# A change to a kernel

A Trainium2 kernel in Tile. Each change is traced through the code before it is run; then its result is given, and at the end why.

## The inputs

From the reference program:

~~~python
kernel_name = 'mk_xattn_ffn_d1_seqx_r4_1a9166'
~~~

The reference program's inputs, by name, type and shape:

~~~text
x: float32 [16, 100, 256]
ctx_768: float32 [16, 361, 192]
L0_xattn_Wq: float32 [256, 1024]
L0_xattn_Wkv: float32 [192, 2048]
L0_xattn_Wproj: float32 [1024, 256]
L0_xattn_bproj: float32 [256]
L0_ffn_router_w: float32 [7, 256]
L0_ffn_routing_bias: float32 [7]
L0_ffn_sw1: float32 [704, 256]
L0_ffn_sw2: float32 [256, 704]
L0_ffn_sw3: float32 [704, 256]
L0_ffn_ew1: float32 [7, 704, 256]
L0_ffn_ew2: float32 [7, 256, 704]
L0_ffn_ew3: float32 [7, 704, 256]
~~~

## The kernel

This version passes the check below.

~~~python
from collections import deque
from contextlib import ExitStack
import concourse.bass as bass
import concourse.tile as tile
from concourse import mybir
from concourse._compat import with_exitstack
from concourse.bass import ds, ts
from concourse.masks import make_identity
PE = mybir.EngineType.PE
ACT = mybir.EngineType.Activation
DVE = mybir.EngineType.DVE
F32 = mybir.dt.float32
I32 = mybir.dt.int32
U32 = mybir.dt.uint32
AF = mybir.ActivationFunctionType
ALU = mybir.AluOpType
AX = mybir.AxisListType
PSUM = bass.MemoryType.PSUM
B, LQ, C = 16, 100, 256
LKV, CTX = 361, 192
H, DK = 16, 64
I, E = 704, 7
P = 128
N = B * LQ
NT = (N + P - 1) // P
LAST = N - (NT - 1) * P
NR = 3
NJ, JC = 3, 121
LP = NJ * JC
NCH = H * DK // P
NI = I // P
HALF = I - NI * P
GROUPS = ((0, 1, 2), (3, 4, 5), (6, 7, 8), (9, 10, 11, 12))
NS = (N - E) // P + E
IA = 3 * P
IB = I - IA
WE = 2 * 2 * I + (NI + 1) * C
QG = 2
HG = 8
EPS = 1e-5
@with_exitstack
def xattn_moe(
    ctx: ExitStack,
    tc: tile.TileContext,
    x: bass.AP,
    ctxT: bass.AP,
    wq: bass.AP,
    wk: bass.AP,
    wv: bass.AP,
    wproj: bass.AP,
    bproj: bass.AP,
    rwT: bass.AP,
    rbias: bass.AP,
    w13: bass.AP,
    w2: bass.AP,
    wex: bass.AP,
    out: bass.AP,
):
    nc = tc.nc
    def rows(t):
        return P if t < NT - 1 else LAST
    const = ctx.enter_context(tc.tile_pool(name="const", bufs=1))
    small = ctx.enter_context(tc.tile_pool(name="small", bufs=2))
    dram = ctx.enter_context(tc.tile_pool(name="dram", bufs=1, space=bass.MemoryType.DRAM))
    acc = const.tile([P, NT, C], F32, name="acc")
    xT = const.tile([P, 2, NT * P], F32, name="xT")
    coef = const.tile([P, NT], F32, name="coef")
    ident = const.tile([P, P], F32, name="ident")
    power = const.tile([P, 4], F32, name="power")
    rank = const.tile([P, E], F32, name="rank")
    rw_sb = const.tile([P, 2, E], F32, name="rw_sb")
    rb_sb = const.tile([P, E], F32, name="rb_sb")
    bp_sb = const.tile([P, C], F32, name="bp_sb")
    onehot = const.tile([P, NT + 1, E], F32, name="onehot")
    below = const.tile([P, P], F32, name="below")
    ones = const.tile([P, P], F32, name="ones")
    steps128 = const.tile([P, NT], F32, name="steps128")
    slot_no = const.tile([1, NS], F32, name="slot_no")
    tri = const.tile([P, E, E], F32, name="tri")
    entry = const.tile([P, NT, 2], I32, name="entry")
    slots = const.tile([P, NS, 2], I32, name="slots")
    empty = const.tile([P, NS, 2], I32, name="empty")
    place = const.tile([P, NT], U32, name="place")
    w_at = const.tile([1, NS], I32, name="w_at")
    w13_sb = const.tile([P, 2, 2 * I], F32, name="w13_sb")
    w2_sb = const.tile([P, NI + 1, C], F32, name="w2_sb")
    xn_d = dram.tile([N, C], F32, name="xn_d")
    base_d = dram.tile([N, C], F32, name="base_d")
    slots_d = dram.tile([NS * P, 2], I32, name="slots_d")
    ps = None
    def banks():
        return ps.tile([P, 2, 512], F32, tag="two", name="two")
    def bank():
        if in_attention:
            return banks()[:, 0, :]
        return ps.tile([P, 512], F32, tag="mm", name="mm", bufs=4)
    in_attention = True
    nc.gpsimd.memset(acc[LAST:, NT - 1, :], 0.0)
    def load_x(g):
        full = [t for t in g if t < NT - 1]
        t0, n = full[0], len(full)
        nc.sync.dma_start(
            acc[:, t0 : t0 + n, :],
            x[t0 * P : (t0 + n) * P, :].rearrange("(t p) c -> p t c", p=P),
        )
        if g[-1] == NT - 1:
            nc.sync.dma_start(acc[:LAST, NT - 1, :], x[(NT - 1) * P :, :])
    make_identity(nc, ident)
    nc.gpsimd.memset(power, -0.5)
    for e in range(E):
        nc.gpsimd.memset(rank[:, e : e + 1], float(E - e))
        nc.gpsimd.memset(tri[:, e, :], 0.0)
        if e:
            nc.gpsimd.memset(tri[:, e, :e], 1.0)
    for j in range(NT):
        nc.gpsimd.memset(steps128[:, j : j + 1], float(j * P))
    for j in range(NS):
        nc.gpsimd.memset(slot_no[:, j : j + 1], float(j))
    nc.gpsimd.memset(ones, 1.0)
    nc.gpsimd.memset(below, 1.0)
    nc.gpsimd.affine_select(below, below, [[1, P]], ALU.is_gt, 0.0, base=0, channel_multiplier=-1)
    nc.gpsimd.iota(entry[:, :, 0:1], [[P, NT], [0, 1]], base=0, channel_multiplier=1)
    nc.gpsimd.memset(empty[:, :, 0:1], N)
    nc.gpsimd.memset(empty[:, :, 1:2], 0)
    nc.gpsimd.memset(onehot[:, NT, :], 0.0)
    def layer_norm(tiles, keep=False):
        n = len(tiles)
        mv = small.tile([P, 4, 2], F32, name="mv")
        rstd = small.tile([P, 4], F32, name="rstd")
        xns = []
        def normalise():
            for i, t in enumerate(tiles):
                st = small.tile([P, 6], F32, name="st")
                nc.vector.bn_stats(st, acc[:, t, :])
                nc.vector.bn_aggr(mv[:, i, :], st)
            nc.vector.tensor_scalar(rstd[:, :n], mv[:, :n, 1], EPS, None, ALU.add)
            nc.gpsimd.tensor_tensor(rstd[:, :n], rstd[:, :n], power[:, :n], ALU.pow)
            for i, t in enumerate(tiles):
                xn = small.tile([P, C], F32, name="xn", bufs=4)
                nc.vector.tensor_scalar(
                    xn, acc[:, t, :], mv[:, i, 0:1], rstd[:, i : i + 1], ALU.subtract, ALU.mult
                )
                if keep:
                    nc.sync.dma_start(xn_d[t * P : t * P + rows(t), :], xn[: rows(t), :])
                else:
                    nc.gpsimd.tensor_tensor(acc[:, t, :], acc[:, t, :], bp_sb, ALU.add)
                xns.append(xn)
        def turn():
            for i in range(0, n, 2):
                tr = bank()
                m = min(2, n - i)
                for o in range(m):
                    for k in range(2):
                        nc.tensor.transpose(
                            tr[:, ds((k * m + o) * P, P)], xns[i + o][:, ts(k, P)], ident
                        )
                nc.scalar.copy(
                    xT[:, :, ds(tiles[i] * P, m * P)],
                    tr[:, : 2 * m * P].rearrange("p (k n) -> p k n", k=2),
                )
        return normalise, turn
    def load_shared():
        nc.sync.dma_start(w13_sb, w13.rearrange("(k p) i -> p k i", p=P))
        nc.sync.dma_start(w2_sb[:, :NI, :], w2[: NI * P].rearrange("(i p) c -> p i c", p=P))
        nc.sync.dma_start(w2_sb[P - HALF :, NI, :], w2[NI * P :])
    def router(tiles):
        t0, n = tiles[0], len(tiles)
        lp = bank()[:, : 4 * E].rearrange("p (t e) -> p t e", e=E)
        for i, t in enumerate(tiles):
            for k in range(2):
                nc.tensor.matmul(
                    lp[:, i, :], xT[:, k, ts(t, P)], rw_sb[:, k, :], start=(k == 0), stop=(k == 1)
                )
        def over_experts(a):
            return a[:, :n].unsqueeze(2).to_broadcast([P, n, E])
        lg = small.tile([P, 4, E], F32, name="lg")
        pr = small.tile([P, 4, E], F32, name="pr")
        eq = small.tile([P, 4, E], F32, name="eq")
        sat = small.tile([P, 4, E], F32, name="sat")
        top = small.tile([P, 4], F32, name="top")
        tw = small.tile([P, 4], F32, name="tw")
        bias = rb_sb.unsqueeze(1).to_broadcast([P, n, E])
        nc.vector.tensor_tensor(lg[:, :n], lp[:, :n], bias, ALU.add)
        nc.vector.tensor_scalar(lg[:, :n], lg[:, :n], -50.0, 50.0, ALU.max, ALU.min)
        nc.scalar.activation(pr[:, :n], lg[:, :n], AF.Exp, scale=-1.0)
        nc.vector.tensor_scalar(pr[:, :n], pr[:, :n], 1.0, None, ALU.add)
        nc.vector.reciprocal(pr[:, :n], pr[:, :n])
        nc.vector.tensor_reduce(top[:, :n], pr[:, :n], AX.X, ALU.max)
        nc.vector.tensor_tensor(eq[:, :n], pr[:, :n], over_experts(top), ALU.is_equal)
        nc.vector.tensor_scalar(sat[:, :n], lg[:, :n], 6.0, None, ALU.is_gt)
        nc.vector.tensor_tensor(sat[:, :n], sat[:, :n], eq[:, :n], ALU.mult)
        lmax = small.tile([P, 4], F32, name="lmax")
        nc.vector.tensor_reduce(lmax[:, :n], lg[:, :n], AX.X, ALU.max)
        nc.vector.tensor_tensor(eq[:, :n], lg[:, :n], over_experts(lmax), ALU.is_equal)
        nc.vector.tensor_tensor(eq[:, :n], eq[:, :n], sat[:, :n], ALU.max)
        nc.vector.tensor_tensor(
            eq[:, :n], eq[:, :n], rank.unsqueeze(1).to_broadcast([P, n, E]), ALU.mult
        )
        nc.vector.tensor_reduce(lmax[:, :n], eq[:, :n], AX.X, ALU.max)
        nc.vector.tensor_tensor(
            onehot[:, t0 : t0 + n, :], eq[:, :n], over_experts(lmax), ALU.is_equal
        )
        if tiles[-1] == NT - 1:
            nc.vector.memset(onehot[LAST:, NT - 1, :], 0.0)
        nc.vector.tensor_scalar(top[:, :n], top[:, :n], 1e-8, 1.0 - 1e-8, ALU.max, ALU.min)
        nc.vector.tensor_scalar(tw[:, :n], top[:, :n], 0.5, 1e-8, ALU.add, ALU.add)
        nc.vector.tensor_scalar(tw[:, :n], tw[:, :n], 0.5, 2.0, ALU.max, ALU.min)
        nc.vector.reciprocal(tw[:, :n], tw[:, :n])
        nc.vector.tensor_scalar(coef[:, t0 : t0 + n], tw[:, :n], 0.5, None, ALU.mult)
        nc.vector.tensor_tensor(
            entry.bitcast(F32)[:, t0 : t0 + n, 1], top[:, :n], tw[:, :n], ALU.mult
        )
    def sort_tokens():
        rp = bank()[:, : (NT + 1) * E].rearrange("p (t e) -> p t e", e=E)
        nc.tensor.matmul(rp, below, onehot, start=True, stop=False)
        for t in range(NT):
            nc.tensor.matmul(
                rp[:, t + 1 :, :],
                ones,
                onehot[:, t : t + 1, :].to_broadcast([P, NT - t, E]),
                start=False,
                stop=(t == NT - 1),
            )
        before = small.tile([P, NT + 1, E], F32, name="before", bufs=1)
        nc.vector.tensor_copy(before, rp)
        over = small.tile([P, E, NT], F32, name="over", bufs=1)
        nc.vector.tensor_tensor(
            over,
            before[:, NT, :].unsqueeze(2).to_broadcast([P, E, NT]),
            steps128.unsqueeze(1).to_broadcast([P, E, NT]),
            ALU.is_gt,
        )
        tiles_of = small.tile([P, E], F32, name="tiles_of", bufs=1)
        nc.vector.tensor_reduce(tiles_of, over, AX.X, ALU.add)
        low = small.tile([P, E, E], F32, name="low", bufs=1)
        nc.vector.tensor_tensor(low, tri, tiles_of.unsqueeze(1).to_broadcast([P, E, E]), ALU.mult)
        first = small.tile([P, E], F32, name="first", bufs=1)
        nc.vector.tensor_reduce(first, low, AX.X, ALU.add)
        at = small.tile([P, E], F32, name="at_e", bufs=1)
        nc.vector.tensor_scalar(at, first, float(P), None, ALU.mult)
        pos = small.tile([P, NT, E], F32, name="pos", bufs=1)
        nc.vector.tensor_tensor(
            pos, before[:, :NT, :], at.unsqueeze(1).to_broadcast([P, NT, E]), ALU.add
        )
        nc.vector.tensor_tensor(pos, pos, onehot[:, :NT, :], ALU.mult)
        posf = small.tile([P, NT], F32, name="posf", bufs=1)
        nc.vector.tensor_reduce(posf, pos, AX.X, ALU.add)
        nc.vector.tensor_copy(place, posf)
        for t in range(NT):
            r = rows(t)
            nc.gpsimd.indirect_dma_start(
                out=slots_d,
                out_offset=bass.IndirectOffsetOnAxis(ap=place[:r, t : t + 1], axis=0),
                in_=entry[:r, t, :],
                in_offset=None,
            )
        nc.sync.dma_start(slots, slots_d.rearrange("(k p) two -> p k two", p=P))
        past = small.tile([1, NS, E - 1], F32, name="past", bufs=1)
        nc.vector.tensor_tensor(
            past,
            slot_no.unsqueeze(2).to_broadcast([1, NS, E - 1]),
            first[:1, 1:].unsqueeze(1).to_broadcast([1, NS, E - 1]),
            ALU.is_ge,
        )
        exp = small.tile([1, NS], F32, name="exp", bufs=1)
        nc.vector.tensor_reduce(exp, past, AX.X, ALU.add)
        nc.vector.tensor_scalar(exp, exp, float(WE), None, ALU.mult)
        nc.vector.tensor_copy(w_at, exp)
    with ExitStack() as attn:
        attn.enter_context(tc.manual_schedule(engines={PE, ACT, DVE}))
        ps = attn.enter_context(tc.tile_pool(name="ps_a", bufs=4, space=PSUM))
        aw = attn.enter_context(tc.tile_pool(name="aw", bufs=1))
        ap2 = attn.enter_context(tc.tile_pool(name="ap2", bufs=2))
        NU = NCH // 2
        wq_sb = aw.tile([P, NU, 2, 2 * P], F32, name="wq_sb")
        wk_sb = aw.tile([P, NU, NR, P], F32, name="wk_sb")
        wv_sb = aw.tile([P, NR, 512], F32, name="wv_sb")
        wp_sb = aw.tile([P, NCH, C], F32, name="wp_sb")
        def load_ctx(b):
            cT = ap2.tile([P, NR, LP], F32, name="cT")
            nc.sync.dma_start(cT, ctxT[b].rearrange("p (k n) -> p k n", k=NR))
            return cT
        wq_r = wq.rearrange("p (u k m) -> p u k m", u=NU, k=2)
        wk_r = wk.rearrange("p (u k m) -> p u k m", u=NU, k=NR)
        cTs = {0: load_ctx(0)}
        for u in range(0, NU, 2):
            nc.sync.dma_start(wk_sb[:, u : u + 2], wk_r[:, u : u + 2])
        load_x(GROUPS[0])
        nc.sync.dma_start(wv_sb, wv.rearrange("p (k m) -> p k m", k=NR))
        for u in range(0, NU, 2):
            nc.sync.dma_start(wq_sb[:, u : u + 2], wq_r[:, u : u + 2])
        nc.sync.dma_start(bp_sb, bproj.to_broadcast([P, C]))
        cTs[1] = load_ctx(1)
        for g in GROUPS[1:]:
            load_x(g)
        nc.sync.dma_start(wp_sb, wproj.rearrange("(m p) c -> p m c", p=P))
        nc.sync.dma_start(rb_sb, rbias.to_broadcast([P, E]))
        nc.sync.dma_start(rw_sb, rwT.rearrange("(k p) e -> p k e", p=P))
        nc.sync.dma_start(slots_d.rearrange("(k p) two -> p k two", p=P), empty)
        load_shared()
        NA = 2 * HG
        ats = []
        for i in range(NA):
            at = aw.tile([LQ, LP], F32, name=f"at{i}")
            nc.gpsimd.memset(at[:, LKV:], 0.0)
            ats.append(at)
        qTs, kTs, vs, resTs = {}, {}, {}, {}
        def q_units(g):
            qT = ap2.tile([P, NCH, QG * LQ], F32, name="qT")
            qTs[g] = qT
            def unit(u):
                pq = banks()[:, :, : QG * LQ]
                for o in range(2):
                    for k in range(2):
                        nc.tensor.matmul(
                            pq[:, o, :],
                            wq_sb[:, u, k, ts(o, P)],
                            xT[:, k, ts(g, QG * LQ)],
                            start=(k == 0),
                            stop=(k == 1),
                        )
                nc.vector.tensor_scalar(
                    qT[:, 2 * u : 2 * u + 2, :], pq, DK**-0.5, None, ALU.mult
                )
            return [lambda u=u: unit(u) for u in range(NU)]
        def pair(operands, height, width):
            to = banks()
            for k in range(NR):
                for o in range(2):
                    nc.tensor.matmul(
                        to[:height, o, :width],
                        *operands(o, k),
                        start=(k == 0),
                        stop=(k == NR - 1),
                    )
            return to
        def key_pairs(b):
            cT = cTs[b]
            kT = ap2.tile([P, NCH, LKV], F32, name="kT")
            kTs[b] = kT
            def keys(u):
                def operands(o, k):
                    r = ts(o, P // 2)
                    return wk_sb[r, u, k, :], cT[r, k, :LKV]
                to = pair(operands, P, LKV)
                def put():
                    if u % 2:
                        nc.vector.tensor_copy(kT[:, 2 * u : 2 * u + 2, :], to[:, :, :LKV])
                    else:
                        nc.scalar.copy(kT[:, 2 * u, :], to[:, 0, :LKV])
                        nc.vector.tensor_copy(kT[:, 2 * u + 1, :], to[:, 1, :LKV])
                return put
            return [lambda u=u: keys(u) for u in range(NU)]
        def value_pairs(b):
            cT = cTs.pop(b)
            v = ap2.tile([JC, NJ, H * DK], F32, name="v")
            vs[b] = v
            def values_of(j):
                def operands(o, k):
                    r = ts(o, P // 2)
                    return cT[r, k, ts(j, JC)], wv_sb[r, k, :]
                to = pair(operands, JC, 512)
                def put():
                    one = nc.vector.tensor_copy if j == 1 else nc.scalar.copy
                    one(v[:, j, :512], to[:JC, 0, :])
                    nc.vector.tensor_copy(v[:, j, 512:], to[:JC, 1, :])
                return put
            return [lambda j=j: values_of(j) for j in range(NJ)]
        def scores(b, c):
            sc = banks()
            for o in range(2):
                r = ts(o, DK)
                nc.tensor.matmul(
                    sc[:LQ, o, :LKV],
                    qTs[b // QG][r, c, ts(b % QG, LQ)],
                    kTs[b][r, c, :],
                    start=True,
                    stop=True,
                )
            nm = ap2.tile([LQ, 2], F32, name="nm", bufs=HG)
            sums = ap2.tile([LQ, 2], F32, name="sums", bufs=HG)
            def exponentials():
                nc.vector.tensor_reduce(nm, sc[:LQ, :, :LKV], AX.X, ALU.max, negate=True)
                for o in range(2):
                    nc.scalar.activation(
                        ats[(2 * c + o) % NA][:, :LKV],
                        sc[:LQ, o, :LKV],
                        AF.Exp,
                        bias=nm[:, o : o + 1],
                        accum_out=sums[:, o : o + 1],
                    )
            def scaling():
                nc.vector.reciprocal(sums, sums)
                for o in range(2):
                    at = ats[(2 * c + o) % NA]
                    nc.gpsimd.tensor_scalar(
                        at[:, :LKV], at[:, :LKV], sums[:, o : o + 1], None, ALU.mult
                    )
            return exponentials, scaling
        def transposes(c):
            tr = banks()
            for o in range(2):
                at = ats[(2 * c + o) % NA]
                for j in range(NJ):
                    nc.tensor.transpose(tr[:JC, o, ts(j, LQ)], at[:, ts(j, JC)], ident[:LQ, :LQ])
            aT = ap2.tile([JC, 2, NJ * LQ], F32, name="aT", bufs=HG // 2)
            copy = nc.scalar.copy if c % 2 else nc.vector.tensor_copy
            copy(aT, tr[:JC, :, : NJ * LQ])
            return aT
        def values(b, g, aTs):
            n2 = HG // 2
            av = bank()[:, : n2 * LQ].rearrange("p (i n) -> p i n", n=LQ)
            for i in range(n2):
                c = g * n2 + i
                for j in range(NJ):
                    for o in range(2):
                        nc.tensor.matmul(
                            av[ts(o, DK), i, :],
                            vs[b][:, j, ds((2 * c + o) * DK, DK)],
                            aTs[i][:, o, ts(j, LQ)],
                            start=(j == 0),
                            stop=(j == NJ - 1),
                        )
            at = b * LQ
            while at < (b + 1) * LQ:
                t = at // P
                n = min((t + 1) * P, (b + 1) * LQ) - at
                if t not in resTs:
                    resTs[t] = ap2.tile([P, NCH, P], F32, name="resT")
                nc.scalar.copy(
                    resTs[t][:, ts(g, n2), ds(at - t * P, n)], av[:, :, ds(at - b * LQ, n)]
                )
                at += n
        def project(t):
            r = rows(t)
            resT = resTs.pop(t)
            pp = bank()
            for c in range(NCH):
                nc.tensor.matmul(
                    pp[:r, :C], resT[:, c, :r], wp_sb[:, c, :], start=(c == 0), stop=(c == NCH - 1)
                )
            nc.vector.tensor_tensor(acc[:r, t, :], pp[:r, :C], acc[:r, t, :], ALU.add)
        def finished(b):
            work = []
            for t in range(NT):
                if b * LQ < min((t + 1) * P, N) <= (b + 1) * LQ:
                    work.append(lambda t=t: project(t))
                    for g in GROUPS:
                        if t == g[-1]:
                            work.extend(layer_norm(g, keep=True))
            return work
        late = deque()
        for g in GROUPS:
            late.extend(layer_norm(g))
        puts = deque()
        def product(pairs):
            if pairs:
                put = pairs.pop(0)()
                if puts:
                    puts.popleft()()
                puts.append(put)
            elif puts:
                puts.popleft()()
        pairs = key_pairs(0)
        while pairs:
            product(pairs)
        late.popleft()()
        pairs = value_pairs(0)
        product(pairs)
        late.popleft()()
        product(pairs)
        product([])
        qs = q_units(0)
        for _ in range(2):
            qs.pop(0)()
        SP = H // HG
        n2 = HG // 2
        steps = [(b, g) for b in range(B) for g in range(SP)]
        for s in range(len(steps) + 1):
            turns, aTs = deque(), []
            if 1 <= s:
                b1, g1 = steps[s - 1]
                turns.extend(range(g1 * n2, (g1 + 1) * n2))
            units = []
            scaling = None
            if s < len(steps):
                b, g = steps[s]
                if g == 0:
                    if b:
                        pairs = value_pairs(b)
                        if b + 1 < B:
                            cTs[b + 1] = load_ctx(b + 1)
                elif b + 1 < B:
                    pairs = key_pairs(b + 1)
                    if (b + 1) % QG == 0:
                        qs = q_units((b + 1) // QG)
                alone = not pairs
                for i in range(n2):
                    if alone and i:
                        aTs.append(transposes(turns.popleft()))
                    exponentials, then = scores(b, g * n2 + i)
                    if puts:
                        puts.popleft()()
                    exponentials()
                    if scaling:
                        scaling()
                    scaling = then
                    if pairs:
                        puts.append(pairs.pop(0)())
                if puts:
                    puts.popleft()()
                units = [qs.pop(0) for _ in range(min(2, len(qs)))]
            if 1 <= s and late:
                units.append(late.popleft())
                if late and units[-1].__name__ == "normalise":
                    units.append(late.popleft())
            for u in units:
                u()
            while turns:
                aTs.append(transposes(turns.popleft()))
            if scaling:
                scaling()
            if 1 <= s:
                values(b1, g1, aTs)
                if g1 == SP - 1:
                    late.extend(finished(b1))
        while len(late) > 2:
            late.popleft()()
    ew = ctx.enter_context(tc.tile_pool(name="ew", bufs=1))
    xp = ctx.enter_context(tc.tile_pool(name="xp", bufs=2))
    sp = ctx.enter_context(tc.tile_pool(name="sp", bufs=3))
    ctx.enter_context(tc.manual_schedule(engines={PE}))
    ps = ctx.enter_context(tc.tile_pool(name="ps_e", bufs=2, space=PSUM))
    in_attention = False
    NB = max(sum(map(rows, g)) for g in GROUPS)
    wex_sb = ew.tile([P, E * WE], F32, name="wex_sb")
    for e in range(E):
        nc.sync.dma_start(wex_sb[:, ts(e, WE)], wex[e])
    NG = 3
    xgs, bgs = [], []
    for i in range(NG):
        xgs.append(ew.tile([P, C], F32, name=f"xg{i}"))
        bgs.append(ew.tile([P, C], F32, name=f"bg{i}"))
        nc.gpsimd.memset(xgs[i], 0.0)
        nc.gpsimd.memset(bgs[i], 0.0)
    def hidden(g):
        n = sum(map(rows, g))
        hT = hs.tile([P, NI + 1, NB], F32, name="hT")
        def product(to, at):
            for k in range(2):
                nc.tensor.matmul(
                    to[:, :n],
                    w13_sb[:, k, ds(at, P)],
                    xT[:, k, ds(g[0] * P, n)],
                    start=(k == 0),
                    stop=(k == 1),
                )
        for i in range(NI):
            both = banks()
            pa, pb = both[:, 0, :], both[:, 1, :]
            product(pa, i * P)
            product(pb, I + HALF + i * P)
            s = sp.tile([P, NB], F32, name="s")
            nc.scalar.activation(s[:, :n], pa[:, :n], AF.Silu)
            nc.vector.tensor_tensor(hT[:, i, :n], pb[:, :n], s[:, :n], ALU.mult)
        pa = banks()[:, 0, :]
        product(pa, NI * P)
        s = sp.tile([P, NB], F32, name="s")
        nc.scalar.activation(s[P - HALF :, :n], pa[:HALF, :n], AF.Silu)
        nc.vector.tensor_tensor(
            hT[P - HALF :, NI, :n], pa[P - HALF :, :n], s[P - HALF :, :n], ALU.mult
        )
        return hT
    def down(g, hT):
        for i, t in enumerate(g):
            r = rows(t)
            y = bank()
            for c in range(NI + 1):
                k = slice(0, P) if c < NI else slice(P - HALF, P)
                nc.tensor.matmul(
                    y[:r, :C], hT[k, c, ds(i * P, r)], w2_sb[k, c, :], start=(c == 0), stop=(c == NI)
                )
            nc.vector.scalar_tensor_tensor(
                acc[:r, t, :], y[:r, :C], coef[:r, t : t + 1], acc[:r, t, :], ALU.mult, ALU.add
            )
            nc.sync.dma_start(base_d[t * P : t * P + r, :], acc[:r, t, :])
    with tc.tile_pool(name="hs", bufs=2) as hs:
        pending = None
        for g in GROUPS:
            hT = hidden(g)
            if late:
                late.popleft()()
                if not late:
                    for each in GROUPS:
                        router(each)
                    sort_tokens()
            if pending is not None:
                down(*pending)
            pending = (g, hT)
        down(*pending)
    hp = ctx.enter_context(tc.tile_pool(name="hp", bufs=2))
    def index(k):
        return bass.IndirectOffsetOnAxis(ap=slots.bitcast(U32)[:, k, 0:1], axis=0)
    def gather(k):
        xg, bg = xgs[k % NG], bgs[k % NG]
        for to, of in ((xg, xn_d), (bg, base_d)):
            nc.gpsimd.indirect_dma_start(
                out=to,
                out_offset=None,
                in_=of,
                in_offset=index(k),
                bounds_check=N - 1,
                oob_is_err=False,
            )
        return bg
    def turn(k):
        tr = bank()
        for j in range(2):
            nc.tensor.transpose(tr[:, ts(j, P)], xgs[k % NG][:, ts(j, P)], ident)
        xgT = xp.tile([P, 2, P], F32, name="xgT")
        nc.scalar.copy(xgT.rearrange("p k n -> p (k n)"), tr[:, : 2 * P])
        return xgT
    def half(k, xgT, at, part, h):
        o, n = (0, IA) if part == 0 else (IA, IB)
        both = banks()
        pa, pb = both[:, 0, :], both[:, 1, :]
        for to, w in ((pa, 0), (pb, I)):
            for j in range(2):
                nc.tensor.matmul(
                    to[:, :n],
                    xgT[:, j, :],
                    wex_sb[:, ds(at + (j * 2 * I + w + o), n)],
                    start=(j == 0),
                    stop=(j == 1),
                )
        s = sp.tile([P, NB], F32, name="s")
        nc.scalar.activation(s[:, :n], pa[:, :n], AF.Silu)
        nc.vector.tensor_tensor(h[:, ds(o, n)], pb[:, :n], s[:, :n], ALU.mult)
    def turn_hidden(h):
        hT = hp.tile([P, NI + 1, P], F32, name="hgT")
        tr = bank()
        for c in range(3):
            nc.tensor.transpose(tr[:, ts(c, P)], h[:, ts(c, P)], ident)
        nc.vector.tensor_copy(
            hT[:, :3, :].rearrange("p c n -> p (c n)"), tr[:, : 3 * P]
        )
        tr = bank()
        for c in range(2):
            nc.tensor.transpose(tr[:, ts(c, P)], h[:, ts(3 + c, P)], ident)
        nc.tensor.transpose(tr[:HALF, ts(2, P)], h[:, NI * P :], ident)
        nc.scalar.copy(hT[:, 3:NI, :].rearrange("p c n -> p (c n)"), tr[:, : 2 * P])
        nc.scalar.copy(hT[:HALF, NI, :], tr[:HALF, ts(2, P)])
        return hT
    def finish(k, at, hT, bg):
        y = bank()
        for c in range(NI + 1):
            r = P if c < NI else HALF
            nc.tensor.matmul(
                y[:, :C],
                hT[:r, c, :],
                wex_sb[:r, ds(at + (4 * I + c * C), C)],
                start=(c == 0),
                stop=(c == NI),
            )
        o = hp.tile([P, C], F32, name="o")
        nc.vector.scalar_tensor_tensor(
            o, y[:, :C], slots.bitcast(F32)[:, k, 1:2], bg, ALU.mult, ALU.add
        )
        nc.gpsimd.indirect_dma_start(
            out=out,
            out_offset=index(k),
            in_=o,
            in_offset=None,
            bounds_check=N - 1,
            oob_is_err=False,
        )
    bg = gather(0)
    xgT = turn(0)
    last = None
    for k in range(NS):
        at = nc.tensor.value_load(w_at[:, k : k + 1], min_val=0, max_val=(E - 1) * WE)
        h = hp.tile([P, I], F32, name="h")
        half(k, xgT, at, 0, h)
        if k + 1 < NS:
            bg1 = gather(k + 1)
            xgT1 = turn(k + 1)
        if last is not None:
            hT = turn_hidden(last[2])
        half(k, xgT, at, 1, h)
        if last is not None:
            finish(last[0], last[1], hT, last[3])
        last = (k, at, h, bg)
        if k + 1 < NS:
            bg, xgT = bg1, xgT1
    finish(last[0], last[1], turn_hidden(last[2]), last[3])
def kernel(**inputs):
    import numpy as np
    import concourse.bacc as bacc
    from concourse.bass_utils import run_bass_kernel_spmd
    a = {k.replace("L0_xattn_", "").replace("L0_ffn_", ""): np.asarray(v) for k, v in inputs.items()}
    w1 = np.concatenate([a["sw1"][None], a["ew1"]]).transpose(0, 2, 1)
    w3 = np.concatenate([a["sw3"][None], a["ew3"]]).transpose(0, 2, 1)
    w2 = np.concatenate([a["sw2"][None], a["ew2"]]).transpose(0, 2, 1)
    ctxT = np.pad(a["ctx_768"].transpose(0, 2, 1), ((0, 0), (0, 0), (0, LP - LKV)))
    ctxT = ctxT.reshape(B, NR, P // 2, LP).transpose(0, 2, 1, 3)
    wkv = a["Wkv"].reshape(NR, P // 2, 2 * H * DK).transpose(1, 0, 2)
    wk = wkv[:, :, : H * DK].reshape(P // 2, NR, NCH // 2, 2, P).transpose(3, 0, 2, 1, 4)
    wv = wkv[:, :, H * DK :].reshape(P // 2, NR, 2, 512).transpose(2, 0, 1, 3)
    w13e = np.concatenate([w1[1:], w3[1:]], axis=2).reshape(E, 2, P, 2 * I)
    w13e = w13e.transpose(0, 2, 1, 3).reshape(E, P, 4 * I)
    w2e = np.pad(w2[1:], ((0, 0), (0, P - HALF), (0, 0))).reshape(E, NI + 1, P, C)
    w2e = w2e.transpose(0, 2, 1, 3).reshape(E, P, (NI + 1) * C)
    arrays = {
        "x": a["x"].reshape(N, C),
        "ctxT": np.concatenate([ctxT, ctxT], axis=1).reshape(B, P, NR * LP),
        "wq": a["Wq"].reshape(2, P, NCH // 2, 2 * P).transpose(1, 2, 0, 3).reshape(P, 2 * H * DK),
        "wk": wk.reshape(P, NR * H * DK // 2),
        "wv": wv.reshape(P, NR * H * DK // 2),
        "wproj": a["Wproj"],
        "bproj": a["bproj"].reshape(1, C),
        "rwT": a["router_w"].T,
        "rbias": a["routing_bias"].reshape(1, E),
        "w13": np.concatenate([w1[0], w3[0][:, NI * P :], w3[0][:, : NI * P]], axis=1),
        "w2": w2[0],
        "wex": np.concatenate([w13e, w2e], axis=2),
    }
    arrays = {f"in_{k}": np.ascontiguousarray(v) for k, v in arrays.items()}
    nc = bacc.Bacc("TRN2", target_bir_lowering=False, num_devices=1)
    args = [
        nc.dram_tensor(k, v.shape, mybir.dt.from_np(v.dtype), kind="ExternalInput").ap()
        for k, v in arrays.items()
    ]
    args.append(nc.dram_tensor("out_x", (N, C), F32, kind="ExternalOutput").ap())
    with tile.TileContext(nc) as tc:
        xattn_moe(tc, *args)
    r = run_bass_kernel_spmd(nc, [arrays], core_ids=[0])
    return r.results[0]["out_x"].reshape(B, LQ, C)
~~~

## The check

Each version is built for the chip and then run in the instruction-level simulator with its race detector on. The run must end, and the outputs must be finite and agree with the reference within bounds. A version can fail by a data race, a semaphore race, a deadlock, NaN or inf, wrong values, a read of memory that it has not written, or a refusal by the build. The simulator fills memory that was never written with NaN and refuses most reads of bytes that still belong to an earlier tile. Tile gives a tile its slot at its first write; tiles of one tag take their slots in the order in which the code first writes them, while other ready work may be reordered; a deadlock over slots is found when the kernel is built.

## Change 1, to the kernel above

~~~diff
--- before.py
+++ after.py
@@ -37,6 +37,7 @@
 WE = 2 * 2 * I + (NI + 1) * C
 QG = 2
 HG = 8
+WARM = 11
 EPS = 1e-5
 @with_exitstack
 def xattn_moe(
@@ -61,6 +62,8 @@
         return P if t < NT - 1 else LAST
     const = ctx.enter_context(tc.tile_pool(name="const", bufs=1))
     small = ctx.enter_context(tc.tile_pool(name="small", bufs=2))
+    ps = ctx.enter_context(tc.tile_pool(name="ps", bufs=8, space=PSUM))
+    ctx.enter_context(tc.manual_schedule(engines={PE}))
     dram = ctx.enter_context(tc.tile_pool(name="dram", bufs=1, space=bass.MemoryType.DRAM))
     acc = const.tile([P, NT, C], F32, name="acc")
     xT = const.tile([P, 2, NT * P], F32, name="xT")
@@ -87,14 +90,12 @@
     xn_d = dram.tile([N, C], F32, name="xn_d")
     base_d = dram.tile([N, C], F32, name="base_d")
     slots_d = dram.tile([NS * P, 2], I32, name="slots_d")
-    ps = None
-    def banks():
-        return ps.tile([P, 2, 512], F32, tag="two", name="two")
     def bank():
-        if in_attention:
-            return banks()[:, 0, :]
-        return ps.tile([P, 512], F32, tag="mm", name="mm", bufs=4)
-    in_attention = True
+        return ps.tile([P, 512], F32, tag="mm", name="mm")
+    nc.vector.memset(ones, 1.0)
+    nothing = bank()
+    for _ in range(WARM):
+        nc.tensor.matmul(nothing[:, :P], ones, ones, start=True, stop=True)
     nc.gpsimd.memset(acc[LAST:, NT - 1, :], 0.0)
     def load_x(g):
         full = [t for t in g if t < NT - 1]
@@ -116,7 +117,6 @@
         nc.gpsimd.memset(steps128[:, j : j + 1], float(j * P))
     for j in range(NS):
         nc.gpsimd.memset(slot_no[:, j : j + 1], float(j))
-    nc.gpsimd.memset(ones, 1.0)
     nc.gpsimd.memset(below, 1.0)
     nc.gpsimd.affine_select(below, below, [[1, P]], ALU.is_gt, 0.0, base=0, channel_multiplier=-1)
     nc.gpsimd.iota(entry[:, :, 0:1], [[P, NT], [0, 1]], base=0, channel_multiplier=1)
@@ -128,13 +128,14 @@
         mv = small.tile([P, 4, 2], F32, name="mv")
         rstd = small.tile([P, 4], F32, name="rstd")
         xns = []
-        def normalise():
+        def moments():
             for i, t in enumerate(tiles):
                 st = small.tile([P, 6], F32, name="st")
                 nc.vector.bn_stats(st, acc[:, t, :])
                 nc.vector.bn_aggr(mv[:, i, :], st)
             nc.vector.tensor_scalar(rstd[:, :n], mv[:, :n, 1], EPS, None, ALU.add)
             nc.gpsimd.tensor_tensor(rstd[:, :n], rstd[:, :n], power[:, :n], ALU.pow)
+        def normalise():
             for i, t in enumerate(tiles):
                 xn = small.tile([P, C], F32, name="xn", bufs=4)
                 nc.vector.tensor_scalar(
@@ -158,7 +159,7 @@
                     xT[:, :, ds(tiles[i] * P, m * P)],
                     tr[:, : 2 * m * P].rearrange("p (k n) -> p k n", k=2),
                 )
-        return normalise, turn
+        return moments, normalise, turn
     def load_shared():
         nc.sync.dma_start(w13_sb, w13.rearrange("(k p) i -> p k i", p=P))
         nc.sync.dma_start(w2_sb[:, :NI, :], w2[: NI * P].rearrange("(i p) c -> p i c", p=P))
@@ -268,7 +269,6 @@
         nc.vector.tensor_copy(w_at, exp)
     with ExitStack() as attn:
         attn.enter_context(tc.manual_schedule(engines={PE, ACT, DVE}))
-        ps = attn.enter_context(tc.tile_pool(name="ps_a", bufs=4, space=PSUM))
         aw = attn.enter_context(tc.tile_pool(name="aw", bufs=1))
         ap2 = attn.enter_context(tc.tile_pool(name="ap2", bufs=2))
         NU = NCH // 2
@@ -309,7 +309,7 @@
             qT = ap2.tile([P, NCH, QG * LQ], F32, name="qT")
             qTs[g] = qT
             def unit(u):
-                pq = banks()[:, :, : QG * LQ]
+                pq = bank()[:, : 2 * QG * LQ].rearrange("p (o n) -> p o n", o=2)
                 for o in range(2):
                     for k in range(2):
                         nc.tensor.matmul(
@@ -324,11 +324,11 @@
                 )
             return [lambda u=u: unit(u) for u in range(NU)]
         def pair(operands, height, width):
-            to = banks()
+            to = bank(), bank()
             for k in range(NR):
                 for o in range(2):
                     nc.tensor.matmul(
-                        to[:height, o, :width],
+                        to[o][:height, :width],
                         *operands(o, k),
                         start=(k == 0),
                         stop=(k == NR - 1),
@@ -344,11 +344,9 @@
                     return wk_sb[r, u, k, :], cT[r, k, :LKV]
                 to = pair(operands, P, LKV)
                 def put():
-                    if u % 2:
-                        nc.vector.tensor_copy(kT[:, 2 * u : 2 * u + 2, :], to[:, :, :LKV])
-                    else:
-                        nc.scalar.copy(kT[:, 2 * u, :], to[:, 0, :LKV])
-                        nc.vector.tensor_copy(kT[:, 2 * u + 1, :], to[:, 1, :LKV])
+                    one = nc.scalar.copy if u < NU - 1 else nc.vector.tensor_copy
+                    one(kT[:, 2 * u, :], to[0][:, :LKV])
+                    nc.vector.tensor_copy(kT[:, 2 * u + 1, :], to[1][:, :LKV])
                 return put
             return [lambda u=u: keys(u) for u in range(NU)]
         def value_pairs(b):
@@ -362,16 +360,16 @@
                 to = pair(operands, JC, 512)
                 def put():
                     one = nc.vector.tensor_copy if j == 1 else nc.scalar.copy
-                    one(v[:, j, :512], to[:JC, 0, :])
-                    nc.vector.tensor_copy(v[:, j, 512:], to[:JC, 1, :])
+                    one(v[:, j, :512], to[0][:JC, :])
+                    nc.vector.tensor_copy(v[:, j, 512:], to[1][:JC, :])
                 return put
             return [lambda j=j: values_of(j) for j in range(NJ)]
         def scores(b, c):
-            sc = banks()
+            sc = bank(), bank()
             for o in range(2):
                 r = ts(o, DK)
                 nc.tensor.matmul(
-                    sc[:LQ, o, :LKV],
+                    sc[o][:LQ, :LKV],
                     qTs[b // QG][r, c, ts(b % QG, LQ)],
                     kTs[b][r, c, :],
                     start=True,
@@ -380,11 +378,13 @@
             nm = ap2.tile([LQ, 2], F32, name="nm", bufs=HG)
             sums = ap2.tile([LQ, 2], F32, name="sums", bufs=HG)
             def exponentials():
-                nc.vector.tensor_reduce(nm, sc[:LQ, :, :LKV], AX.X, ALU.max, negate=True)
                 for o in range(2):
+                    nc.vector.tensor_reduce(
+                        nm[:, o : o + 1], sc[o][:LQ, :LKV], AX.X, ALU.max, negate=True
+                    )
                     nc.scalar.activation(
                         ats[(2 * c + o) % NA][:, :LKV],
-                        sc[:LQ, o, :LKV],
+                        sc[o][:LQ, :LKV],
                         AF.Exp,
                         bias=nm[:, o : o + 1],
                         accum_out=sums[:, o : o + 1],
@@ -397,15 +397,13 @@
                         at[:, :LKV], at[:, :LKV], sums[:, o : o + 1], None, ALU.mult
                     )
             return exponentials, scaling
-        def transposes(c):
-            tr = banks()
-            for o in range(2):
-                at = ats[(2 * c + o) % NA]
-                for j in range(NJ):
-                    nc.tensor.transpose(tr[:JC, o, ts(j, LQ)], at[:, ts(j, JC)], ident[:LQ, :LQ])
-            aT = ap2.tile([JC, 2, NJ * LQ], F32, name="aT", bufs=HG // 2)
-            copy = nc.scalar.copy if c % 2 else nc.vector.tensor_copy
-            copy(aT, tr[:JC, :, : NJ * LQ])
+        def transposes(h):
+            tr = bank()
+            at = ats[h % NA]
+            for j in range(NJ):
+                nc.tensor.transpose(tr[:JC, ts(j, LQ)], at[:, ts(j, JC)], ident[:LQ, :LQ])
+            aT = ap2.tile([JC, NJ * LQ], F32, name="aT", bufs=HG)
+            (nc.scalar.copy if h % 2 else nc.vector.tensor_copy)(aT, tr[:JC, : NJ * LQ])
             return aT
         def values(b, g, aTs):
             n2 = HG // 2
@@ -417,7 +415,7 @@
                         nc.tensor.matmul(
                             av[ts(o, DK), i, :],
                             vs[b][:, j, ds((2 * c + o) * DK, DK)],
-                            aTs[i][:, o, ts(j, LQ)],
+                            aTs[2 * i + o][:, ts(j, LQ)],
                             start=(j == 0),
                             stop=(j == NJ - 1),
                         )
@@ -440,36 +438,39 @@
                     pp[:r, :C], resT[:, c, :r], wp_sb[:, c, :], start=(c == 0), stop=(c == NCH - 1)
                 )
             nc.vector.tensor_tensor(acc[:r, t, :], pp[:r, :C], acc[:r, t, :], ALU.add)
+        projections, norms = deque(), deque()
         def finished(b):
-            work = []
             for t in range(NT):
                 if b * LQ < min((t + 1) * P, N) <= (b + 1) * LQ:
-                    work.append(lambda t=t: project(t))
-                    for g in GROUPS:
-                        if t == g[-1]:
-                            work.extend(layer_norm(g, keep=True))
-            return work
-        late = deque()
+                    projections.append(t)
+        def between():
+            if norms:
+                norms.popleft()()
+            if projections:
+                t = projections.popleft()
+                project(t)
+                for g in GROUPS[:-1]:
+                    if t == g[-1]:
+                        norms.extend(layer_norm(g, keep=True))
         for g in GROUPS:
-            late.extend(layer_norm(g))
+            norms.extend(layer_norm(g))
         puts = deque()
         def product(pairs):
-            if pairs:
-                put = pairs.pop(0)()
-                if puts:
-                    puts.popleft()()
-                puts.append(put)
-            elif puts:
+            puts.append(pairs.pop(0)())
+            if len(puts) > 1:
                 puts.popleft()()
         pairs = key_pairs(0)
-        while pairs:
-            product(pairs)
-        late.popleft()()
+        product(pairs)
+        product(pairs)
+        norms.popleft()()
+        product(pairs)
+        product(pairs)
         pairs = value_pairs(0)
         product(pairs)
-        late.popleft()()
+        norms.popleft()()
         product(pairs)
-        product([])
+        puts.popleft()()
+        norms.popleft()()
         qs = q_units(0)
         for _ in range(2):
             qs.pop(0)()
@@ -480,8 +481,7 @@
             turns, aTs = deque(), []
             if 1 <= s:
                 b1, g1 = steps[s - 1]
-                turns.extend(range(g1 * n2, (g1 + 1) * n2))
-            units = []
+                turns.extend(range(g1 * HG, (g1 + 1) * HG))
             scaling = None
             if s < len(steps):
                 b, g = steps[s]
@@ -497,7 +497,8 @@
                 alone = not pairs
                 for i in range(n2):
                     if alone and i:
-                        aTs.append(transposes(turns.popleft()))
+                        for _ in range(2):
+                            aTs.append(transposes(turns.popleft()))
                     exponentials, then = scores(b, g * n2 + i)
                     if puts:
                         puts.popleft()()
@@ -509,13 +510,10 @@
                         puts.append(pairs.pop(0)())
                 if puts:
                     puts.popleft()()
-                units = [qs.pop(0) for _ in range(min(2, len(qs)))]
-            if 1 <= s and late:
-                units.append(late.popleft())
-                if late and units[-1].__name__ == "normalise":
-                    units.append(late.popleft())
-            for u in units:
-                u()
+                for _ in range(min(2, len(qs))):
+                    qs.pop(0)()
+            if 1 <= s:
+                between()
             while turns:
                 aTs.append(transposes(turns.popleft()))
             if scaling:
@@ -523,15 +521,12 @@
             if 1 <= s:
                 values(b1, g1, aTs)
                 if g1 == SP - 1:
-                    late.extend(finished(b1))
-        while len(late) > 2:
-            late.popleft()()
+                    finished(b1)
+        while norms or projections:
+            between()
     ew = ctx.enter_context(tc.tile_pool(name="ew", bufs=1))
     xp = ctx.enter_context(tc.tile_pool(name="xp", bufs=2))
     sp = ctx.enter_context(tc.tile_pool(name="sp", bufs=3))
-    ctx.enter_context(tc.manual_schedule(engines={PE}))
-    ps = ctx.enter_context(tc.tile_pool(name="ps_e", bufs=2, space=PSUM))
-    in_attention = False
     NB = max(sum(map(rows, g)) for g in GROUPS)
     wex_sb = ew.tile([P, E * WE], F32, name="wex_sb")
     for e in range(E):
@@ -556,14 +551,13 @@
                     stop=(k == 1),
                 )
         for i in range(NI):
-            both = banks()
-            pa, pb = both[:, 0, :], both[:, 1, :]
+            pa, pb = bank(), bank()
             product(pa, i * P)
             product(pb, I + HALF + i * P)
             s = sp.tile([P, NB], F32, name="s")
             nc.scalar.activation(s[:, :n], pa[:, :n], AF.Silu)
             nc.vector.tensor_tensor(hT[:, i, :n], pb[:, :n], s[:, :n], ALU.mult)
-        pa = banks()[:, 0, :]
+        pa = bank()
         product(pa, NI * P)
         s = sp.tile([P, NB], F32, name="s")
         nc.scalar.activation(s[P - HALF :, :n], pa[:HALF, :n], AF.Silu)
@@ -585,19 +579,22 @@
             )
             nc.sync.dma_start(base_d[t * P : t * P + r, :], acc[:r, t, :])
     with tc.tile_pool(name="hs", bufs=2) as hs:
-        pending = None
-        for g in GROUPS:
-            hT = hidden(g)
-            if late:
-                late.popleft()()
-                if not late:
-                    for each in GROUPS:
-                        router(each)
-                    sort_tokens()
-            if pending is not None:
-                down(*pending)
-            pending = (g, hT)
-        down(*pending)
+        moments, normalise, turn_last = layer_norm(GROUPS[-1], keep=True)
+        moments()
+        normalise()
+        for g in GROUPS[:-1]:
+            router(g)
+        hT0 = hidden(GROUPS[0])
+        turn_last()
+        hT1 = hidden(GROUPS[1])
+        router(GROUPS[-1])
+        down(GROUPS[0], hT0)
+        hT2 = hidden(GROUPS[2])
+        sort_tokens()
+        down(GROUPS[1], hT1)
+        hT3 = hidden(GROUPS[3])
+        down(GROUPS[2], hT2)
+        down(GROUPS[3], hT3)
     hp = ctx.enter_context(tc.tile_pool(name="hp", bufs=2))
     def index(k):
         return bass.IndirectOffsetOnAxis(ap=slots.bitcast(U32)[:, k, 0:1], axis=0)
@@ -622,8 +619,7 @@
         return xgT
     def half(k, xgT, at, part, h):
         o, n = (0, IA) if part == 0 else (IA, IB)
-        both = banks()
-        pa, pb = both[:, 0, :], both[:, 1, :]
+        pa, pb = bank(), bank()
         for to, w in ((pa, 0), (pb, I)):
             for j in range(2):
                 nc.tensor.matmul(
~~~

### Trace

1. The diff, hunk by hunk.
 - Adds `WARM = 11`.
 - Opens one PSUM pool `ps`, `bufs=8`, for the whole kernel, with an outer `manual_schedule(engines={PE})`. The two later pools go.
 - `bank()` is now always one `[P, 512]` F32 tile of tag "mm". `banks()` goes. A VectorE memset of `ones` and 11 warm-up matmuls into `nothing` are added, and the GpSimd memset of `ones` is removed.
 - `layer_norm` returns three closures: `moments, normalise, turn`.
 - `q_units` packs 2 x 200 columns into one bank. `pair` and `scores` take two banks each, with `put` and `exponentials` adapted.
 - `transposes(h)` works per head, with `aT` `bufs=HG`. `values` indexes `aTs[2 * i + o]`.
 - `late` splits into `projections` and `norms`, drained by `between()`. The prologue is reordered, and the step loop calls `between()` once per step.
 - The tail (`hidden`, `half`, router, sort, down) is rewritten with single banks and an explicit order.

2. PSUM space. A `[P, 512]` F32 tile is 2048 bytes per partition, one bank, and 8 of them fill the 8 banks. The old `ps_a` was 4 x 2 banks, and no pool now stands beside `ps`. The packed q tile is 2 * 2 * 100 = 400 columns. It fits, and its two accumulation groups run one after the other: `o=0` finishes k=0,1 before `o=1` starts. By the Trainium skill's page "PSUM — Partial Sum Buffer", a second `first_mm` clears only bits, and the first group is already complete, so its data stay. Closed.

3. Warm-up. `nc.vector.memset(ones, 1.0)` precedes the matmuls that read `ones`. The memset covers [P, P], and the matmul writes `nothing[:, :P]`, 128 columns. Nothing reads `nothing`, so its slot is free after the eleventh matmul. `sort_tokens` still finds `ones` at 1.0. Closed.

4. Does slot pressure block PE? In a loop trip with pairs, scores takes 2 banks, one waiting pair holds 2, and the next pair takes 2. That waiting pair's `put` is written before the next pair's matmuls, and `exponentials` also comes before them. Transposes take one bank each, with the copy right after. At most 6 banks are live before a release that the in-order engines reach without needing later PE work. Closed.

5. Head indexing. `turns` is `range(g1 * 8, (g1 + 1) * 8)`, so h is 0..7 or 8..15, and `ats[h % 16]` is the tile that `scores` filled as `ats[(2 * c + o) % NA]`. For g1=1, i=3, o=1: c=7 and h=15, and `aTs[2 * 3 + 1]` is the eighth entry, h=15. Eight `aT` tiles are live and `bufs` is 8. Closed.

6. The order of norms. Four groups extend `norms` to 12 entries: moments0, normalise0, turn0, moments1, normalise1, turn1, and so on. The prologue has three `norms.popleft()()`: the first after two key products, the second after one value product, the third after `puts.popleft()()`. They run moments0, normalise0 and turn0. `turn0` writes xT columns 0..383 (tiles 0, 1, 2). `q_units(0)` reads `xT[:, k, ts(0, 200)]`, columns 0..199. All written.

7. The loop, with `steps[s] = (s // 2, s % 2)`:
 - s=0 (b=0, g=0): the last two units of `q_units(0)` run. `between()` is skipped, since `1 <= s` is false.
 - s=1 (0,1): `pairs = key_pairs(1)`. (b+1) % 2 = 1, so there is no new `qs`. `between()` pops moments1.
 - s=2 (1,0): `between()` pops normalise1.
 - s=3 (1,1): (b+1) % 2 = 0, so `qs = q_units(1)`. After the i loop, `for _ in range(min(2, len(qs))): qs.pop(0)()` runs units 0 and 1. Only then comes `if 1 <= s: between()`, which pops turn1.

8. Question: which columns do those two units read? `xT[:, k, ts(g, QG * LQ)]` with g=1 is columns 200..399. GROUPS[1] is tiles 3, 4, 5, columns 384..767, and its only writer so far is turn1's `nc.scalar.copy(xT[:, :, ds(tiles[i] * P, m * P)], ...)`. Columns 384..399, both k halves, therefore have no writer before the matmuls of units 0 and 1.

9. Can another write or scheduler freedom save it? No memset of `xT` exists; the early memsets cover `acc[LAST:, NT - 1, :]`, masks and small tables. `xT` is a `const` tile, `bufs=1`, so no earlier tile supplied bytes. PE and ACT are both under manual schedule in this block, so the q matmuls stay ahead of turn1's transposes. A dependency could not lift a later write over an earlier read either: it makes turn1's copy wait for the q reads. The 16 columns are still at the never-written fill when read.

10. How did the old code avoid it? There `late` held normalise and turn pairs, and at s=1 both were taken together (`if late and units[-1].__name__ == "normalise"`), so xT 384..767 was written at s=1, two steps before `q_units(1)`. Three entries per group at one per step move the turn to the end of s=3, after the q units. The count confirms the finding.

11. Effect. `pq` columns 184..199 (tokens 384..399, batch 3) depend on those unwritten columns for units 0 and 1, and through `qT` so do the scores of batch 3. Units 2 and 3 run at s=4, after turn1, and are sound.

12. Later q groups. `q_units(2)` at s=7 reads 400..599, written by turn1 at s=3. turn2 runs at s=6 and covers 768..1151, before `q_units(3)` at s=11 reads 600..799. turn3 runs at s=9. Only g=1 fails.

13. The tail. `finished` queues tiles, and `GROUPS[:-1]` leaves the last group's norm to the tail, where moments and normalise run at once and `turn_last()` precedes `router(GROUPS[-1])` and `hidden(GROUPS[3])`. `sort_tokens()` follows all four routers. `base_d` stores from all `down` calls precede the gathers. Closed.

14. Weighing. The fault of steps 7 to 9 is certain on every schedule and met early, in the fourth attention step. It is a read of SBUF columns never written. The cause is the unwritten read, so that is the forecast. No build refusal, race or deadlock was found ahead of it.

Verdict before the run: it reads memory that it has not written, or goes out of bounds (chance of passing: 3 in 100).

### Result

The version read memory that it had not written, or went out of bounds.

~~~text
RuntimeError: Attempt to read data for sbuf tensor xT_69 (id: 7) accessed memory that's partially uninitialized
~~~

## Trying a fix

Step 8 found this fault: `xT_69` is `xT`, and "partially uninitialized" fits its columns 200..399, of which only 384..399 are unwritten. A repair must put turn1 before `q_units(1)`; moving the unit loop behind `between()` keeps one norm per step.

~~~diff
--- before.py
+++ after.py
@@ -511,8 +511,8 @@
                 if puts:
                     puts.popleft()()
-                for _ in range(min(2, len(qs))):
-                    qs.pop(0)()
             if 1 <= s:
                 between()
+            for _ in range(min(2, len(qs))):
+                qs.pop(0)()
             while turns:
                 aTs.append(transposes(turns.popleft()))
~~~

At s=3 turn1 now writes columns 384..767 before units 0 and 1 read 200..399. At s=0 the units still run, and at s=32 `qs` is empty. The second norms stay behind the q reads: group 0 turns at s=12, group 1 at s=20, group 2 at s=28. No waiting `put` holds a bank at the swap. The remaining risk is a fault in the rewritten tail, which the stopped run never reached. Chance of passing: 88 in 100.

The patched version passed the check.

The run confirms that turn1 ahead of the q units removes the unwritten read, and the rewritten tail, which the forecast left open, passed too; the patched version was not run on a chip. The patch cures the fault by order, and the change stays whole. At s=3 the first two units now wait for turn1's copy instead of going ahead of it. No other q group needs mending.

## Why change 1 failed

The deciding rule is the check's: a matmul's read of bytes of its moving operand that no write has reached stops the run. Before the change the units also came first within their step, but `late` had delivered turn1 at s=1, so their place within s=3 did not matter.

A chip would be harmed too (not run). The copy is written after the reads, so the matmuls would take whatever SBUF held there, giving wrong queries for tokens 384 to 399 in units 0 and 1.

The trace in hindsight. Steps 7 and 8 decided it: the schedule of three closures per group set against the column range of `q_units(1)`. Step 10's account of the old order and step 12's later groups (turn2 at s=6, turn3 at s=9, reads from s=7 and s=11) also hold. Steps 4 and 13 closed the bank count and the tail. The failing version was built, and a deadlock over slots is found when the kernel is built, so its run already bears out that step 4 saw none. The patched version leaves the tail untouched and only reorders work within a step, and it passes, which supports step 13 in the simulator only.

To carry over. When a queued producer is split into more closures at one per step, recount the step at which its last closure writes, and compare it with the first consumer whose index range overlaps what that closure writes, even by a few columns across a group boundary, including their order within that step.
